# A change to a kernel

A Trainium2 kernel in raw Bass. Each change is traced through the code before it is run; then its result is given, and at the end why.

## The inputs

From the reference program:

~~~python
kernel_name = 'mk_gps_d1_gnn_r8_0c1124'
~~~

The reference program's inputs, by name, type and shape:

~~~text
x: float32 [2500, 512]
src: int32 [80000]
dst: int32 [80000]
L0_gnn_W_e: float32 [8, 512, 64]
L0_gnn_W_r: float32 [8, 512, 64]
L0_gnn_a: float32 [8, 320]
L0_mix_W_in: float32 [512, 512]
L0_mix_b_in: float32 [512]
L0_mix_Wq: float32 [64, 32]
L0_mix_Wk: float32 [64, 32]
L0_mix_Wv: float32 [64, 64]
L0_mix_W_out: float32 [512, 512]
L0_mix_b_out: float32 [512]
L0_ffn_gate_w: float32 [8, 512]
L0_ffn_w1: float32 [8, 256, 512]
L0_ffn_w2: float32 [8, 512, 256]
L0_ffn_w3: float32 [8, 256, 512]
L0_ffn_sw1: float32 [256, 512]
L0_ffn_sw2: float32 [512, 256]
~~~

## The kernel

This version passes the check below. Parts that the changes do not touch are left out, as marked.

~~~python
import concourse.bass as bass
from concourse import mybir
from contextlib import ExitStack
F32 = mybir.dt.float32
BF16 = mybir.dt.bfloat16
I32 = mybir.dt.int32
ALU = mybir.AluOpType
ACT = mybir.ActivationFunctionType
AX = mybir.AxisListType
N, E, F, HEADS, D = 2500, 80000, 512, 8, 64
SLICE, EXPERTS, INNER = 32, 8, 256
P = 128
# ... lines 13 to 15 left out
GROUP = 2
GE = GROUP * P
# ... lines 18 to 22 left out
ST = GROUPS * GROUP
# ... lines 24 to 39 left out
R = D // KF
PARTS = 3
EW = F + HEADS
BIG = 1e38
SMALLEST = 1e-15
def linker(eng, sem, base=0):
# ... lines 46 to 52 left out
def DS(start, size):
    return bass.ds(start, size)
def at_least(eng, sem, value):
    if value > 0:
        eng.wait_ge(sem, value)
def in_turns(turns, steps, bufs):
    groups = min(turns * bufs, MAX_GROUPS)
    for n in range(groups + max(behind for behind, _ in steps)):
# ... lines 61 to 72 left out
def clear_semaphores(nc, sems):
    with nc.Block() as block:
        @block.gpsimd
        def _(pool):
# ... lines 77 to 79 left out
def sort_and_project(nc, a, const, edge, vectors, mix, group_block, merged, x_sb, parts_space, tab_v, tab_e, tab_k, tab_q, tab_wv, parts, source_terms, local_ids):
    ident, ones, eps, row, rowb, identb, tri, col = (const[k] for k in ("ident", "ones", "eps", "row", "rowb", "identb", "tri", "col"))
    with ExitStack() as ctx:
# ... lines 83 to 87 left out
        def sem(name):
            sems.append(ctx.enter_context(nc.semaphore(name)))
            return sems[-1]
        WIDE = ROW_SETS * P
        space = sb("head_space", [P, 3 * KF * F + 2 * KF * HEADS + HEADS * D + 2 * EDGE_COLS + 3 * WIDE + WIDE // 2 + ST])
# ... lines 93 to 105 left out
        a_row = of_parts(HEADS * 5 * D).rearrange("p (h i d) -> p h i d", h=HEADS, d=D)
        half_prd = of_space(HEADS * D).rearrange("p (h d) -> p h d", h=HEADS)
# ... lines 108 to 122 left out
        row_of = of_space(ST).rearrange("p (v j) -> p v j", j=GROUP)
# ... lines 124 to 130 left out
        wqk2, wv2 = sb("wqk2", [P, 4 * SLICE]), sb("wv2", [P, 2 * D])
# ... lines 132 to 181 left out
        rows_out, kt_out, qt_out = ([sem(f"{n}_out{h}") for h in range(2)] for n in ("rows", "kt", "qt"))
# ... lines 183 to 197 left out
        def _(sp):
            sp.dma_start(src_i, a["src"].rearrange("(p t) -> p t", t=EDGE_COLS)).then_inc(edges_in, 16)
            sp.dma_start(dst_i, a["dst"].rearrange("(p t) -> p t", t=EDGE_COLS)).then_inc(edges_in, 16)
# ... lines 201 to 204 left out
            for tile, part in ((a_abs, 3), (prd, 4)):
                for h in range(HEADS):
                    sp.dma_start(tile[h * R:(h + 1) * R, :], a["L0_gnn_a"][h, part * D:(part + 1) * D].rearrange("(c r) -> r c", r=R),
# ... lines 208 to 237 left out
        def _(pool):
# ... lines 239 to 251 left out
            def a_part(i):
                return a_row[:, :, i, :].unsqueeze(2).broadcast_to([P, HEADS, KF, D])
# ... lines 254 to 290 left out
        def _(dve):
# ... lines 292 to 300 left out
            rows = [late[:, h * WIDE:(h + 1) * WIDE] for h in range(2)]
            v.memset(rows[0][:, EDGE_COLS:WIDE], float(PAD_RECORD))
# ... lines 303 to 314 left out
            link(v.scalar_tensor_tensor(rows[0][:, 0:EDGE_COLS], src_i, float(KEY), dst_i, ALU.mult, ALU.add))
            place = [0]
            def row_steps(h, sets):
                width = sets * P
                while h > 1:
                    h //= 2
                    low, out = (one[:, 0:width].rearrange("p (n w h) -> p n w h", w=2, h=h) for one in (rows[place[0]], rows[1 - place[0]]))
                    link(order(low[:, :, 0, :], low[:, :, 1, :], out[:, :, 0, :], out[:, :, 1, :]))
                    place[0] = 1 - place[0]
            for k in range(1, ROW_BITS + 1):
                h = 1 << (k - 1)
                low, out = (one.rearrange("p (n w h) -> p n w h", w=2, h=h) for one in (rows[place[0]], rows[1 - place[0]]))
# ... lines 327 to 365 left out
            def count_below():
                for n, x in enumerate((0, P - 1)):
                    ins = v.tensor_tensor(below[:, n, :, :], final[:, :, x].unsqueeze(1).broadcast_to([P, NB, ROW_SETS]),
                                          limit[:, :].unsqueeze(2).broadcast_to([P, NB, ROW_SETS]), ALU.is_lt)
                link(ins)
                v.tensor_reduce(below_sum[:, :, :], below[:, :, :, :], AX.X, ALU.add).then_inc(below_set, 1)
            def table():
# ... lines 373 to 380 left out
                link(v.tensor_tensor(passed[:, :, :], v_iota[:, :].unsqueeze(2).broadcast_to([P, V_SETS, NB - 1]),
                                     v_start[:, 1:NB].unsqueeze(1).broadcast_to([P, V_SETS, NB - 1]), ALU.is_ge))
                v.tensor_tensor(shift_step[:, 0:NB - 1], shift[:, 1:NB], shift[:, 0:NB - 1], ALU.subtract)
                link(v.tensor_reduce(block_of[:, :], passed[:, :, :], AX.X, ALU.add))
                link(v.tensor_tensor(moved[:, :, :], passed[:, :, :], shift_step[:, 0:NB - 1].unsqueeze(1).broadcast_to([P, V_SETS, NB - 1]), ALU.mult))
# ... lines 386 to 388 left out
                link(v.tensor_scalar(group_of[:, :], group_of[:, :], float(WIDE // GROUP - 1), None, ALU.min))
# ... lines 390 to 393 left out
            def picks():
                dve.wait_ge(spread_done, 1)
                for j in range(GROUP):
                    ins = v.tensor_scalar(row_of[:, :, j], ps_mirror[:, 0:GROUPS], float(GROUP), float(j), ALU.mult, ALU.add)
# ... lines 398 to 403 left out
            def split_keys():
# ... lines 405 to 410 left out
                v.scalar_tensor_tensor(local_b[:, :, :], block_of[0:V_ROWS, :].unsqueeze(2).broadcast_to([V_ROWS, V_SETS, GE]), -float(L), source_of[:, :, :], ALU.mult, ALU.add)
                link(v.tensor_scalar(source_i, key_i, KEY.bit_length() - 1, None, ALU.logical_shift_right))
                v.tensor_scalar(edge["dst"][:, :], key_i, KEY - 1, None, ALU.bitwise_and)
                link(v.tensor_copy(source, source_i))
                v.scalar_tensor_tensor(edge["local"][:, :].rearrange("p (v j) -> p v j", j=GROUP), block_row[:, :].unsqueeze(2).broadcast_to([P, GROUPS, GROUP]),
                                       -float(L), source.rearrange("p (v j) -> p v j", j=GROUP), ALU.mult, ALU.add).then_inc(map_done, 1)
# ... lines 417 to 436 left out
            def shift_q(t):
# ... lines 438 to 442 left out
                v.tensor_tensor(q_exp[:, :, :], q, q_max[:, :].unsqueeze(2).broadcast_to([L, HEADS, SLICE]), ALU.subtract).then_inc(q_shifted, 1)
# ... lines 444 to 456 left out
            def soften_q(t):
# ... lines 458 to 462 left out
                v.tensor_tensor(q_soft[t % 2][:, :].rearrange("p (h s) -> p h s", h=HEADS), q_exp[:, :, :],
                                q_inv[:, :].unsqueeze(2).broadcast_to([L, HEADS, SLICE]), ALU.mult).then_inc(q_set, 1)
# ... lines 465 to 523 left out
        def _(pe):
# ... lines 525 to 538 left out
            for c in range(KF):
                half = c % 2 * D
                t_.matmul(ps_sq[0:1, c * 2 * SLICE:(c + 1) * 2 * SLICE], b_in_col[:, c:c + 1], wqk2[:, 0:2 * SLICE], start=True, stop=True)
                t_.matmul(ps_sq[half:half + D, 256 + c // 2:257 + c // 2], wqk2[:, 2 * SLICE:4 * SLICE], b_in_col[:, c:c + 1], start=True, stop=True)
# ... lines 543 to 587 left out
            def pick_keys():
# ... lines 589 to 592 left out
                for c in range(V_SETS):
                    for j in range(GROUP):
                        place = ps_mirror[0:V_ROWS, c * GE + j * P:c * GE + (j + 1) * P] if c < 2 else ps_plain[0:V_ROWS, 1024 - GE + j * P:1024 - GE + (j + 1) * P]
                        for s in range(ROW_SETS):
                            wanted = pick[:, s, :].rearrange("p (v j) -> p v j", j=GROUP)[:, c * V_ROWS:(c + 1) * V_ROWS, j]
# ... lines 598 to 663 left out
        def _(act):
# ... lines 665 to 667 left out
            for h in range(2):
                act.dma_start(wqk2[h * D:(h + 1) * D, h * SLICE:(h + 1) * SLICE], a["L0_mix_Wq"]).then_inc(mix_in, 16)
                act.dma_start(wqk2[h * D:(h + 1) * D, (2 + h) * SLICE:(3 + h) * SLICE], a["L0_mix_Wk"]).then_inc(mix_in, 16)
                act.dma_start(wv2[h * D:(h + 1) * D, h * D:(h + 1) * D], a["L0_mix_Wv"]).then_inc(mix_in, 16)
            act.dma_start(b_in_col[:, :], a["L0_mix_b_in"].rearrange("(k p) -> p k", p=P), allow_slow_non_contiguous=True).then_inc(mix_in, 16)
            act.dma_start(a_row, a["L0_gnn_a"].rearrange("h (c d) -> h c d", d=D).partition_broadcast(P)).then_inc(a_in, 16)
# ... lines 674 to 739 left out
            for t in range(NB):
# ... lines 741 to 757 left out
                sc.copy(row_e[0:L, t % 2, :].rearrange("p (h x) -> p h x", h=HEADS)[:, :, 0:D], ps_he[0:L, :].rearrange("p (h d) -> p h d", h=HEADS)).then_inc(he_kept, 1)
# ... lines 759 to 784 left out
def score_edges(nc, a, const, edge, vectors, group_block, tab_v, parts, source_terms, scores, merged, keys, keys_in, local_ids):
    ident, row, col = const["ident"], const["row"], const["col"]
    BUFS, RING, TURN = 3, 6, 12
    ID_GROUPS, ID_SETS = 4, 3
    PAIRS, MARKS, TURNED, SET = 3, 7, 3, P // (GROUP * HEADS)
    assert GROUPS % SET == 0 and SET % 2 == 0
    TURNS = GROUPS // TURN
    assert TURNS * TURN == GROUPS and GROUP == 2 and ID_GROUPS * ID_SETS == TURN
    HALF = EW // 2
    KEYS_APART = GROUPS // 2 // (HEADS + 1)
    with ExitStack() as ctx:
# ... lines 796 to 799 left out
        def sem(name):
            return ctx.enter_context(nc.semaphore(name))
        def sbs(name, shape, dt=F32):
            return [sb(f"{name}{h}", shape, dt) for h in range(BUFS)]
        rows = [sb(f"rows_v{q}", [P, GROUP, EW]) for q in range(RING)]
# ... lines 805 to 808 left out
        terms = [sb(f"edge_terms{m}", [P, HEADS, SET * GROUP]) for m in range(2)]
# ... lines 810 to 821 left out
        gathered = [sem(f"gathered{h}") for h in range(RING)]
# ... lines 823 to 836 left out
        def _(sp):
# ... lines 838 to 847 left out
            for n in range(MAX_GROUPS // 2):
# ... lines 849 to 855 left out
                if ends_set(2 * n + 1):
# ... lines 857 to 860 left out
                    for h in range(HEADS):
                        sp.dma_start(scores[PARTS * HEADS + h, k * SET * GE:(k * SET + size) * GE].rearrange("(t e) -> t e", e=P),
                                     score[u % BUFS][h * SET * GROUP:(h * SET + size) * GROUP, 0:P]).then_inc(score_out[u % BUFS], 16)
# ... lines 864 to 867 left out
        def _(pool):
            for n in range(MAX_GROUPS):
                q = n % RING
                if n >= RING:
                    pool.wait_ge(collected, n - RING + 1)
                    pool.wait_ge(turned, n - RING + 1)
                for j in range(GROUP):
                    tile = n * GROUP + j
                    nc.gpsimd.indirect_dma_start(rows[q][:, j, :], None, tab_v,
                                                 bass.IndirectOffsetOnAxis(ap=edge["dst"][:, tile:tile + 1], axis=0)).then_inc(gathered[q], 16)
        @block.vector
        def _(dve):
            v = nc.vector
            v.memset(zero_scores[:, :], 0.0).then_inc(zeros_set, 1)
            def locate(n, q, turn):
                if n % 2 == 0:
                    pair = n // 2
                    at_least(dve, ids_in[q // ID_GROUPS], turn * 16 + 16)
# ... lines 886 to 889 left out
            def multiply(n, q, turn):
                h = n // 2 % PAIRS
                at_least(dve, abs_set, n // 2 * 2 + 2)
# ... lines 893 to 902 left out
        def _(pe):
            block_of = {}
            def turn_differences(n, q, turn):
                block_of[q] = pe.value_load(group_block[0:1, DS(n, 1)], min_val=0, max_val=NB - 1)
                bank = ps_w[n % TURNED]
                at_least(pe, gathered[q % RING], 16 * GROUP * (n // RING + 1))
                at_least(pe, abs_set, n - TURNED + 1)
                for c in range(KF):
                    for j in range(GROUP):
                        nc.tensor.matmul(bank[:, c, j * P:(j + 1) * P], rows[q % RING][:, j, c * P:(c + 1) * P], ident[:, :], is_transpose=True, start=c % 2 == 0 and j == 0, stop=False, skip_group_check=True)
                at_least(pe, located, n // 2 + 1)
# ... lines 914 to 918 left out
            def add_heads(n, q, turn):
                if n % 2 == 1:
                    pair = n // 2
                    u = use_of(pair)
                    at_least(pe, z_set, n + 1)
                    at_least(pe, score_kept, u - 1)
# ... lines 925 to 931 left out
                if ends_set(n):
                    k = n // SET
                    u = use_of_terms(k)
                    at_least(pe, collected, n + 1)
                    at_least(pe, score_kept, u - 1)
# ... lines 937 to 939 left out
        def _(act):
            sc = nc.scalar
            def fetch_ids(n, q, turn):
                if q % ID_GROUPS == 0:
                    at_least(act, located, (n - TURN + ID_GROUPS) // 2)
                    act.dma_start(ids[q // ID_GROUPS][:, :], local_ids[DS(n, ID_GROUPS), :].rearrange("g x -> (g x)").partition_broadcast(L)).then_inc(ids_in[q // ID_GROUPS], 16)
            def magnitudes(n, q, turn):
                h = n // 2 % PAIRS
                at_least(act, turned, n + 1)
# ... lines 949 to 951 left out
            def collect(n, q, turn):
                if n >= 2 * SET:
                    act.wait_ge(summed, use_of_terms(n // SET - 2) + 1)
                t = n % SET * GROUP
                act.wait_ge(gathered[q % RING], 16 * GROUP * (n // RING + 1))
                sc.copy(terms[n // SET % 2][:, :, t:t + GROUP].rearrange("p h t -> p t h"), rows[q % RING][:, :, F:EW]).then_inc(collected, 1)
            def keep_use(u, height, width):
                act.wait_ge(summed, u + 1)
                at_least(act, score_out[u % BUFS], 16 * stores_before(u))
# ... lines 961 to 967 left out
def softmax_weights(nc, const, scores, keys, keys_in, carry, weights, from_left, sums):
    with ExitStack() as ctx:
        def sb(name, shape, dt=F32):
            return ctx.enter_context(nc.sbuf_tensor(name, shape, dt))
        def sem(name):
            return ctx.enter_context(nc.semaphore(name))
# ... lines 974 to 977 left out
        end_keys, nothing = sb("end_keys", [P, 2]), sb("nothing", [P, 1])
# ... lines 979 to 996 left out
        def _(sp):
# ... lines 998 to 1010 left out
        def _(dve):
# ... lines 1012 to 1030 left out
            v.tensor_copy(ends[:, 0:1], from_left[:, PIECE - 1:PIECE])
            link(v.tensor_copy(ends[:, 1:2], from_right[:, 0:1]))
            dve.sem_inc(ends_set, 1)
            link(v.tensor_tensor(from_right[:, :], from_left[:, :], from_right[:, :], ALU.max))
            dve.sem_inc(left_used, 1)
            dve.wait_ge(pieces_in, 16)
            v.tensor_tensor_scan(state[:, :, 0], pieces[:, :, 2], pieces[:, :, 0], -BIG, ALU.add, ALU.max)
            v.tensor_tensor_scan(state[:, ::-1, 1], pieces[:, ::-1, 3], pieces[:, ::-1, 1], -BIG, ALU.add, ALU.max)
            link(v.memset(carries[:, :, :], -BIG))
            v.tensor_copy(carries[:, 1:CHUNKS, 0], state[:, 0:CHUNKS - 1, 0])
            v.tensor_copy(carries[:, 0:CHUNKS - 1, 1], state[:, 1:CHUNKS, 1]).then_inc(carries_set, 1)
            dve.wait_ge(carry_in, 16)
            for begin, end in stretches:
                at = slice(begin, end)
                link(v.scalar_tensor_tensor(from_right[:, at], in_first[:, at], carry_p[:, 0:1], from_right[:, at], ALU.add, ALU.max))
                link(v.scalar_tensor_tensor(from_right[:, at], in_last[:, at], carry_p[:, 1:2], from_right[:, at], ALU.add, ALU.max))
                v.tensor_tensor(alpha[:, at], alpha[:, at], from_right[:, at], ALU.subtract).then_inc(shifted, 1)
        @block.scalar
        def _(act):
            flat_sums = sums.rearrange("p b f -> p (b f)")
            size = flat_sums.shape[1]
            act.wait_ge(nothing_set, 1)
            nc.scalar.copy(flat_sums[:, PIECE:size], nothing[0:L, 0:1].broadcast_to([L, size - PIECE]))
            act.wait_ge(left_used, 1)
            nc.scalar.copy(flat_sums[:, 0:PIECE], nothing[0:L, 0:1].broadcast_to([L, PIECE]))
            for n, (begin, end) in enumerate(stretches):
                act.wait_ge(shifted, n + 1)
                nc.scalar.activation(alpha[:, begin:end], alpha[:, begin:end], ACT.Exp).then_inc(exped, 1)
                for b, (i, size) in enumerate(batches):
                    if begin <= i * P < end:
                        act.wait_ge(turned[b % 2], b // 2 + 1)
                        turned_batch = ps_t[b % 2][:, 0:size, :].rearrange("p x (h c) -> p c x h", h=HEADS)
                        ins = nc.scalar.copy(weights[:, :, i:i + size, :], turned_batch)
                        ins.then_inc(kept[b % 2], 1)
        @block.tensor
        def _(pe):
            for b, (i, size) in enumerate(batches):
                pe.wait_ge(exped, i // STRETCH + 1)
                if b >= 2:
                    pe.wait_ge(kept[b % 2], b // 2)
                for x in range(size):
                    ins = nc.tensor.transpose(ps_t[b % 2][:, x, :], alpha[:, (i + x) * P:(i + x + 1) * P], const["ident"][:, :])
                ins.then_inc(turned[b % 2], 1)
def gather_messages(nc, a, const, edge, mix, group_block, weights, tab_e, sums, x_sb, tab_k, tab_q, tab_wv):
    row, col, ones, ident = (const[k] for k in ("row", "col", "ones", "ident"))
    MIX_FROM, MIX_EVERY = 16, 6
    KEYS_DONE = MIX_FROM + MIX_EVERY * NB
    ROWS_FROM = KEYS_DONE + 20
    assert ROWS_FROM + MIX_EVERY * NB + 6 <= MAX_GROUPS
    BUFS, SUMS, RING, TURN, MARKS, LAID = 3, 2, 6, 12, 4, 28
    TURNS = GROUPS // TURN
    HALF = EW // 2
    assert TURNS * TURN == GROUPS and TURN == 2 * RING and TURN % MARKS == 0
    with ExitStack() as ctx:
        def sb(name, shape, dt=F32):
            return ctx.enter_context(nc.sbuf_tensor(name, shape, dt))
        def sem(name):
            return ctx.enter_context(nc.semaphore(name))
        rows = [sb(f"rows_e{q}", [P, GROUP, EW]) for q in range(RING)]
        messages = [sb(f"messages{h}", [P, GROUP, EW]) for h in range(BUFS)]
        onehot = [sb(f"node_onehot{h}", [P, GROUP, L]) for h in range(MARKS)]
        ps_sum = [ctx.enter_context(nc.psum_tensor(f"ps_sum{h}", [L, 2, 512], F32)) for h in range(SUMS)]
        PAIR = GROUP * HEADS
        ps_beside = ctx.enter_context(nc.psum_tensor("ps_beside", [P, 512], F32))
        laid = ps_beside[:, 0:LAID * PAIR]
        TILES = 3
        kt, qt = ([sb(f"{n}_in{h}", [P, 2, L]) for h in range(TILES)] for n in ("kt", "qt"))
        k_rows, xn = [sb(f"k_rows{h}", [L, 2 * P]) for h in range(2)], [sb(f"xn_again{h}", [L, F]) for h in range(2)]
        kxn, kxn_t, kvw, kv_t = sb("kxn", [P, 2, F]), sb("kxn_t", [P, 2, KF, P]), sb("kvw", [P, 2, F]), sb("kv_t", [P, 2, 2, P])
        w_v, w_out, b_out_row = sb("w_v", [P, KF, F]), sb("w_out", [P, KF, F]), sb("b_out_row", [1, F])
        k_sums, k_sum, k_inv = sb("k_sums", [P, 2, NB]), sb("k_sum", [P, 2]), sb("k_inv", [P, 2])
        first_row, above, same_head, first_head = sb("first_row", [P, 2, 2]), sb("above", [P, 2, P]), sb("same_head", [P, 2, P]), sb("first_head", [1, P])
        ps_acc = [ctx.enter_context(nc.psum_tensor(f"ps_acc{g}", [P, F], F32)) for g in range(2)]
        ps_mix = ctx.enter_context(nc.psum_tensor("ps_mix", [P, F], F32))
        row_banks = (ps_mix, ps_acc[0], ps_acc[1])
        mix_names = ("k_exped", "k_summed", "k_done", "k_kept", "xk_set", "kxn_added", "kxn_set", "kxn_turned", "kxn_kept", "kv_done", "kv_set", "kvw_done", "kvw_kept", "mix_done", "mix_added", "mix_link")
        m = {n: sem(n) for n in mix_names}
        kt_in, qt_in, w_in = [sem(f"kt_in{h}") for h in range(TILES)], [sem(f"qt_in{h}") for h in range(TILES)], sem("mix_w_in")
        def mix_tile(n, begin, after):
            t, left = divmod(n - begin - after, MIX_EVERY)
# ... lines 1111 to 1117 stand in the diff
        def _(sp):
            sp.dma_start(w_v[:, :, :].rearrange("p k f -> p (k f)"), tab_wv).then_inc(w_in, 16)
            sp.dma_start(w_out[:, :, :], a["L0_mix_W_out"].rearrange("(k p) f -> p k f", p=P)).then_inc(w_in, 16)
            sp.dma_start(b_out_row[:, :], a["L0_mix_b_out"].rearrange("(o f) -> o f", o=1)).then_inc(w_in, 16)
            for t in range(NB):
                if t >= TILES:
                    sp.wait_ge(m["k_done"], t - TILES + 1)
                    sp.wait_ge(m["k_summed"], t - TILES + 1)
                sp.dma_start(kt[t % TILES][:, :, :].rearrange("p g n -> p (g n)"), tab_k[t * P:(t + 1) * P, :]).then_inc(kt_in[t % TILES], 16)
            for t in range(NB):
                if t >= TILES:
                    sp.wait_ge(m["mix_done"], t - TILES + 1)
                sp.dma_start(qt[t % TILES][:, :, :].rearrange("p g n -> p (g n)"), tab_q[t * P:(t + 1) * P, :]).then_inc(qt_in[t % TILES], 16)
        @block.gpsimd
# ... lines 1132 to 1143 stand in the diff
            def weigh(n, q, turn):
                h = q % BUFS
# ... lines 1146 to 1156 stand in the diff
                at_least(dve, added, n)
                total = sums[:, DS(b, 1), :].rearrange("p o (i x) -> p (o i) x", i=2)
                v.tensor_tensor(total, ps_sum[q % SUMS][:, :, 0:HALF], total, ALU.add).then_inc(added, 1)
            link = linker(dve, m["mix_link"])
            def mark_heads():
                v.tensor_scalar(first_row[:, 0, 0:1], col[:, 0:1], float(D), float(SLICE), ALU.is_ge, ALU.mult)
                v.tensor_scalar(first_head[:, :], row[0:1, :], float(SLICE), None, ALU.is_lt)
                link(v.tensor_scalar(first_row[:, 0, 1:2], col[:, 0:1], float(D), float(SLICE), ALU.is_ge, ALU.mult))
                v.tensor_scalar(first_row[:, 0, 1:2], first_row[:, 0, 1:2], float(2 * SLICE), None, ALU.add)
                link(v.tensor_scalar(first_row[:, 1, 0:1], first_row[:, 0, 0:1], float(SLICE), None, ALU.add))
                link(v.tensor_scalar(first_row[:, 1, 1:2], first_row[:, 0, 1:2], float(SLICE), None, ALU.add))
                for c in range(2):
                    ins = v.tensor_scalar(above[:, c, :], row[:, :], first_row[:, 0, c:c + 1], None, ALU.is_ge)
                link(ins)
                for c in range(2):
                    ins = v.scalar_tensor_tensor(same_head[:, c, :], row[:, :], first_row[:, 1, c:c + 1], above[:, c, :], ALU.is_lt, ALU.mult)
                link(ins)
            def sum_and_normalize(t):
                dve.wait_ge(m["k_exped"], t + 1)
                v.tensor_reduce(k_sums[:, :, t], kt[t % TILES][:, :, :], AX.X, ALU.add).then_inc(m["k_summed"], 1)
                if t >= 2:
                    dve.wait_ge(m["kxn_added"], t - 1)
                v.tensor_scalar(xn[t % 2][:, :].rearrange("n (k p) -> n k p", k=KF), x_sb[:, t, :].rearrange("n (p k) -> n k p", k=KF),
                                mix["moments"][:, t, 0:1], mix["rstd"][:, t:t + 1], ALU.subtract, ALU.mult).then_inc(m["xk_set"], 1)
            def divide():
                dve.wait_ge(m["k_summed"], NB)
                link(v.tensor_reduce(k_sum[:, :], k_sums[:, :, :], AX.X, ALU.add))
                link(v.reciprocal(k_inv[:, :], k_sum[:, :]))
                dve.wait_ge(m["kxn_added"], NB)
                for g in range(2):
                    v.tensor_scalar(kxn[:, g, :], ps_acc[g][:, :], k_inv[:, g:g + 1], None, ALU.mult).then_inc(m["kxn_set"], 1)
            def keep_kv():
                dve.wait_ge(m["kv_done"], 2)
                for g in range(2):
                    for c in range(2):
                        ins = v.scalar_tensor_tensor(kv_t[:, g, c, :], ps_mix[:, (2 * g + c) * P:(2 * g + c + 1) * P], mix["bv_col"][:, 2 * g + c:2 * g + c + 1], same_head[:, c, :], ALU.add, ALU.mult)
                ins.then_inc(m["kv_set"], 1)
            def add_mix(t):
                dve.wait_ge(m["mix_done"], t + 1)
                v.tensor_tensor(x_sb[:, t, :], row_banks[t % 3][0:L, :], x_sb[:, t, :], ALU.add).then_inc(m["mix_added"], 1)
            def mix_step(n, q, turn):
                t = mix_tile(n, MIX_FROM, 1)
                if t is not None:
                    sum_and_normalize(t)
                t = mix_tile(n, ROWS_FROM, 3)
                if t is not None:
                    add_mix(t)
                if n == MIX_FROM - 2:
                    mark_heads()
                elif n == KEYS_DONE + 3:
                    divide()
                elif n == KEYS_DONE + 13:
                    keep_kv()
            in_turns(TURNS, ((0, weigh), (1, add_up), (1, mix_step)), TURN)
        @block.tensor
# ... lines 1212 to 1220 stand in the diff
                ins.then_inc(summed, 1)
            def turn_k(t):
                pe.wait_ge(m["k_exped"], t + 1)
                at_least(pe, m["k_kept"], t)
                for g in range(2):
                    ins = nc.tensor.transpose(ps_mix[0:L, g * P:(g + 1) * P], kt[t % TILES][:, g, :], ident[:, :])
                ins.then_inc(m["k_done"], 1)
            def add_kxn(t):
                pe.wait_ge(m["k_kept"], t + 1)
                pe.wait_ge(m["xk_set"], t + 1)
                for g in range(2):
                    ins = nc.tensor.matmul(ps_acc[g][:, :], k_rows[t % 2][:, g * P:(g + 1) * P], xn[t % 2][:, :], start=t == 0, stop=t == NB - 1)
                ins.then_inc(m["kxn_added"], 1)
            def turn_kxn(g):
                pe.wait_ge(m["kxn_set"], 2)
                for k in range(KF):
                    ins = nc.tensor.transpose(ps_acc[g][:, k * P:(k + 1) * P], kxn[:, g, k * P:(k + 1) * P], ident[:, :])
                ins.then_inc(m["kxn_turned"], 1)
            def project_kv(g):
                pe.wait_ge(m["kxn_kept"], 2)
                pe.wait_ge(w_in, 48)
                for c in range(2):
                    for k in range(KF):
                        ins = nc.tensor.matmul(ps_mix[:, (2 * g + c) * P:(2 * g + c + 1) * P], w_v[:, k, (2 * g + c) * P:(2 * g + c + 1) * P], kxn_t[:, g, k, :], start=k == 0, stop=k == KF - 1)
                ins.then_inc(m["kv_done"], 1)
            def project_out(g):
                pe.wait_ge(m["kv_set"], 1)
                if g == 0:
                    nc.tensor.matmul(ps_acc[0][:, :], first_head[:, :], b_out_row[:, :], start=True, stop=False)
                for c in range(2):
                    ins = nc.tensor.matmul(ps_acc[g][:, :], kv_t[:, g, c, :], w_out[:, 2 * g + c, :], start=g == 1 and c == 0, stop=c == 1)
                ins.then_inc(m["kvw_done"], 1)
            def mix_row(t):
                pe.wait_ge(m["kvw_kept"], 1)
                pe.wait_ge(qt_in[t % TILES], 16 * (t // TILES + 1))
                at_least(pe, m["mix_added"], t - 2)
                for g in range(2):
                    ins = nc.tensor.matmul(row_banks[t % 3][0:L, :], qt[t % TILES][:, g, :], kvw[:, g, :], start=g == 0, stop=g == 1)
                ins.then_inc(m["mix_done"], 1)
            def mix_step(n, q, turn):
                t = mix_tile(n, MIX_FROM, 1)
                if t is not None:
                    turn_k(t)
                t = mix_tile(n, MIX_FROM, 3)
                if t is not None:
                    add_kxn(t)
                t = mix_tile(n, ROWS_FROM, 0)
                if t is not None:
                    mix_row(t)
                if KEYS_DONE + 5 <= n < KEYS_DONE + 7:
                    turn_kxn(n - KEYS_DONE - 5)
                elif KEYS_DONE + 9 <= n < KEYS_DONE + 11:
                    project_kv(n - KEYS_DONE - 9)
                elif KEYS_DONE + 15 <= n < KEYS_DONE + 17:
                    project_out(n - KEYS_DONE - 15)
            in_turns(TURNS, ((0, add_edges), (0, mix_step)), TURN)
        @block.scalar
        def _(act):
            sc = nc.scalar
            def lay_weights(n, q, turn):
                if n % LAID == 0:
                    size = min(LAID, MAX_GROUPS - n)
                    at_least(act, messages_set, n)
                    sc.copy(laid[:, 0:size * PAIR], tile_weights[:, n * GROUP:(n + size) * GROUP, :].rearrange("p j h -> p (j h)")).then_inc(weights_laid, 1)
            def distances(n, q, turn):
                at_least(act, summed, n - MARKS + 1)
                for j in range(GROUP):
                    tile = n * GROUP + j
                    ins = sc.activation(onehot[q % MARKS][:, j, :], row[:, 0:L], ACT.Abs, bias=edge["local"][:, tile:tile + 1], scale=-1.0)
                ins.then_inc(distance_set, 1)
            def marks(n, q, turn):
                at_least(act, distance_set, n + 1)
                one = onehot[q % MARKS][:, :, :].rearrange("p j l -> p (j l)")
                sc.activation(one, one, ACT.Relu, bias=ones[:, 0:1], scale=-1.0).then_inc(onehot_set, 1)
            def exp_k(t):
                act.wait_ge(kt_in[t % TILES], 16 * (t // TILES + 1))
                for g in range(2):
                    ins = sc.activation(kt[t % TILES][:, g, :], kt[t % TILES][:, g, :], ACT.Exp, bias=mix["k_max"][:, g:g + 1])
                ins.then_inc(m["k_exped"], 1)
            def keep_k(t):
                act.wait_ge(m["k_done"], t + 1)
                at_least(act, m["kxn_added"], t - 1)
                sc.copy(k_rows[t % 2][:, :], ps_mix[0:L, 0:2 * P]).then_inc(m["k_kept"], 1)
            def mix_step(n, q, turn):
                t = mix_tile(n, MIX_FROM, 0)
                if t is not None:
                    exp_k(t)
                t = mix_tile(n, MIX_FROM, 2)
                if t is not None:
                    keep_k(t)
                if KEYS_DONE + 7 <= n < KEYS_DONE + 9:
                    g = n - KEYS_DONE - 7
                    act.wait_ge(m["kxn_turned"], g + 1)
                    sc.copy(kxn_t[:, g, :, :].rearrange("p k n -> p (k n)"), ps_acc[g][:, :]).then_inc(m["kxn_kept"], 1)
                elif n == KEYS_DONE + 18:
                    act.wait_ge(m["kvw_done"], 2)
                    for g in range(2):
                        ins = sc.copy(kvw[:, g, :], ps_acc[g][:, :])
                    ins.then_inc(m["kvw_kept"], 1)
            in_turns(TURNS, ((0, lay_weights), (0, distances), (1, marks), (1, mix_step)), TURN)
def route_and_share(nc, a, const, ffn, x_sb, sums, spare, raw_space, idle, tokens, tab_x, tab_r, residual_out, experts_in):
    ident, tri, ones, row, eps = (const[k] for k in ("ident", "tri", "ones", "row", "eps"))
    IH = INNER // P
    BOUNDS = (0, 1) + tuple(range(4, NB + 1, 4))
    NC = len(BOUNDS) - 1
    STAGED = 4
    HG = EXPERTS + INNER
    LOW = 14
    LISTED_AT = 1
    HALF_BITS = 6
    assert BOUNDS[NC] == NB
    with ExitStack() as ctx:
        def sb(name, shape, dt=F32):
            return ctx.enter_context(nc.sbuf_tensor(name, shape, dt))
        def ps(name, shape):
            return ctx.enter_context(nc.psum_tensor(name, shape, F32))
        def sem(name):
            return ctx.enter_context(nc.semaphore(name))
        rest = raw_space[:, 0:STAGED * F]
        staged = [rest[0:L, h * F:(h + 1) * F] for h in range(STAGED)]
        in_place = rest[0:L, 0:NB * P // 2].bitcast(BF16).rearrange("p (t x) -> p t x", t=NB)
        in_tile = idle[0][0:L, 0:NB * TOKEN_TILES].rearrange("p (t c) -> p t c", t=NB)
        halves_in_tile = idle[1][0:L, 0:NB * TOKEN_TILES].bitcast(BF16).rearrange("p (t i c) -> p t i c", t=NB, i=2)
        xn2_t = [one[:, 0:KF * L].rearrange("p (k n) -> p k n", k=KF) for one in idle]
        hid_low = sb("hidden_low", [L, LOW, HG])
        hid_high = spare[0:L, 0:(NB - LOW) * HG].rearrange("p (t c) -> p t c", c=HG)
        shared_t = [sb(f"shared_t{h}", [P, IH, L]) for h in range(2)]
        inverse = sb("inverse", [L, NB * HEADS])
        stats, moments = sb("stats2", [L, NB, 6]), sb("moments2", [L, NB, 2])
        deviation, rstd = sb("deviation2", [L, NB]), sb("rstd2", [L, NB])
        logits = sb("logits", [L, NB, EXPERTS])
        best, chosen = sb("best_logit", [L, NB]), sb("chosen", [L, NB])
        is_best, candidate = sb("is_best", [L, NB, EXPERTS]), sb("candidate", [L, NB, EXPERTS])
        far = sb("far_iota", [L, EXPERTS])
        routed, running, ahead = sb("routed", [L, NB, EXPERTS]), sb("running", [L, NB, EXPERTS]), sb("ahead_tiles", [L, NB, EXPERTS])
        zeros = sb("zeros_nb", [L, NB])
        tiles_i, tiles_f = sb("tiles_i", [L, EXPERTS], I32), sb("tiles_f", [L, EXPERTS])
        tile_end, tile_start = sb("tile_end", [L, EXPERTS]), sb("tile_start", [L, EXPERTS])
        slot_f, slot_i = sb("token_slot_f", [L, NB]), sb("token_slot", [L, NB], I32)
        place_i, place_f = sb("place_i", [L, 2, NB], I32), sb("place_f", [L, 2, NB])
        half_i, half_f = sb("half_i", [L, 2, NB], I32), sb("half_f", [L, 2, NB])
        listed, unused = sb("listed", [P, TOKEN_TILES]), sb("unused", [P, TOKEN_TILES])
        tile_cmp, tile_sum = sb("tile_cmp", [1, TOKEN_TILES, EXPERTS]), sb("tile_sum", [1, TOKEN_TILES])
        tile_iota = sb("tile_iota", [1, TOKEN_TILES])
        ids = sb("token_ids", [L, NB], I32)
        ps_xt = [ps(f"ps_xt2{h}", [P, F]) for h in range(2)]
# ... lines 1367 to 1380 left out
        def _(sp):
# ... lines 1382 to 1390 left out
        def _(pool):
# ... lines 1392 to 1403 left out
        def _(dve):
# ... lines 1405 to 1407 left out
            link(v.tensor_scalar(inverse[:, :], by_heads[:, :, D], 1e-16, None, ALU.add))
# ... lines 1409 to 1411 left out
            def share_out(c):
                heads = slice(BOUNDS[c] * HEADS, BOUNDS[c + 1] * HEADS)
                by_head = by_heads[:, heads, 0:D]
                link(v.tensor_tensor(by_head, by_head, inverse[:, heads].unsqueeze(2).broadcast_to([L, len(tiles(c)) * HEADS, D]), ALU.mult))
            def add_up(c):
                at = slice(BOUNDS[c], BOUNDS[c + 1])
                one = x_sb[:, at, :].rearrange("p b (h d) -> p (b h) d", d=D)
                link(v.tensor_tensor(one, one, by_heads[:, BOUNDS[c] * HEADS:BOUNDS[c + 1] * HEADS, 0:D], ALU.add))
# ... lines 1420 to 1447 left out
            iota = row[0:L, 0:EXPERTS].unsqueeze(1).broadcast_to(shape)
# ... lines 1449 to 1454 left out
            link(v.tensor_tensor(is_best[:, :, :], logits[:, :, :], best[:, :].unsqueeze(2).broadcast_to(shape), ALU.is_equal))
            link(v.tensor_scalar(is_best[:, :, :], is_best[:, :, :], -float(EXPERTS), None, ALU.mult))
            link(v.tensor_tensor(candidate[:, :, :], is_best[:, :, :], far[:, :].unsqueeze(1).broadcast_to(shape), ALU.add))
            link(v.tensor_reduce(chosen[:, :], candidate[:, :, :], AX.X, ALU.min))
            link(v.tensor_tensor(routed[:, :, :], iota, chosen[:, :].unsqueeze(2).broadcast_to(shape), ALU.is_equal))
# ... lines 1460 to 1469 left out
            link(v.tensor_tensor(tile_cmp[:, :, :], tile_iota[:, :].unsqueeze(2).broadcast_to([1, TOKEN_TILES, EXPERTS]),
                                 tile_start[0:1, :].unsqueeze(1).broadcast_to([1, TOKEN_TILES, EXPERTS]), ALU.is_ge))
# ... lines 1472 to 1474 left out
            link(v.tensor_tensor(candidate[:, :, :], ps_slot.rearrange("p (t e) -> p t e", e=EXPERTS),
                                 tile_start[:, :].unsqueeze(1).broadcast_to(shape), ALU.add))
# ... lines 1477 to 1484 left out
            v.tensor_tensor(in_place, row[0:L, :].unsqueeze(1).broadcast_to([L, NB, P]), place_f[:, 1, :].unsqueeze(2).broadcast_to([L, NB, P]), ALU.is_equal)
            link(v.tensor_tensor(in_tile, row[0:L, 0:TOKEN_TILES].unsqueeze(1).broadcast_to([L, NB, TOKEN_TILES]),
                                 place_f[:, 0, :].unsqueeze(2).broadcast_to([L, NB, TOKEN_TILES]), ALU.is_equal))
            for i in range(2):
                ins = v.tensor_tensor(halves_in_tile[:, :, i, :], in_tile, half_f[:, i, :].unsqueeze(2).broadcast_to([L, NB, TOKEN_TILES]), ALU.mult)
# ... lines 1490 to 1505 left out
        def _(pe):
# ... lines 1507 to 1562 left out
        def _(act):
# ... lines 1564 to 1603 left out
def run_experts(nc, const, ffn, tokens, tab_x, tab_r, residual_out, experts_in, out):
    ident = const["ident"]
    LAST = TOKEN_TILES - 1
    with ExitStack() as ctx:
# ... lines 1608 to 1611 left out
        def sem(name):
            return ctx.enter_context(nc.semaphore(name))
        rows, residual = sb("token_rows", [P, F]), sb("residual", [P, F])
# ... lines 1615 to 1617 left out
        names = "gathered residual_in turned kept up_done tanh_set gated hidden_set h_turned h_kept y_done y_set y_out".split()
# ... lines 1619 to 1621 left out
        def _(pool):
            for t in range(TOKEN_TILES + 3):
                if t < TOKEN_TILES:
                    pool.wait_ge(s["turned"], t + 1)
                    nc.gpsimd.indirect_dma_start(rows[:, :], None, tab_x, bass.IndirectOffsetOnAxis(ap=tokens["id"][:, t:t + 1], axis=0)).then_inc(s["gathered"], 16)
# ... lines 1627 to 1630 left out
                if 2 <= t <= TOKEN_TILES + 1:
                    nc.gpsimd.indirect_dma_start(residual[:, :], None, tab_r, bass.IndirectOffsetOnAxis(ap=tokens["id"][:, t - 2:t - 1], axis=0)).then_inc(s["residual_in"], 16)
                if t >= 3:
                    nc.gpsimd.indirect_dma_start(out, bass.IndirectOffsetOnAxis(ap=tokens["place"][:, t - 3:t - 2], axis=0), y[:, :], None,
# ... lines 1635 to 1637 left out
        def _(dve):
# ... lines 1639 to 1661 left out
        def _(pe):
# ... lines 1663 to 1665 left out
            def turn(t):
                pe.wait_ge(s["gathered"], t * 16 + 16)
                pe.wait_ge(s["kept"], t + 1)
                for k in range(KF):
                    ins = t_.transpose(ps_t[:, k * P:(k + 1) * P], rows[:, k * P:(k + 1) * P], ident[:, :])
# ... lines 1671 to 1706 left out
        def _(act):
# ... lines 1708 to 1732 left out
def program(nc, a, out):
# ... lines 1734 to 1741 left out
    with ExitStack() as ctx:
        def sb(name, shape, dt=F32):
            return ctx.enter_context(nc.sbuf_tensor(name, shape, dt))
        def sem(name):
            return ctx.enter_context(nc.semaphore(name))
        const = make_constants(nc, sb)
        edge = {"dst": sb("edge_dst", [P, ST], I32), "local": sb("edge_local", [P, ST])}
# ... lines 1749 to 1760 left out
        sort_and_project(nc, a, const, edge, vectors, mix, group_block, merged, x_sb, edge_space[:, :], tab_v, tab_e, tab_k, tab_q, tab_wv, parts, source_terms, local_ids)
# ... lines 1762 to 1766 left out
        with nc.sbuf_tensor("keys", [P, PIECE + 2], I32) as keys:
            score_edges(nc, a, const, edge, vectors, group_block, tab_v, parts, source_terms, scores, merged, keys, keys_in, local_ids)
            softmax_weights(nc, const, scores, keys, keys_in, carry, weights, sums_space[:, 0:PIECE], sums)
        gather_messages(nc, a, const, edge, mix, group_block, weights, tab_e, sums, x_sb, tab_k, tab_q, tab_wv)
# ... lines 1771 to 1773 left out
        idle = [edge["local"][:, :], edge["dst"][:, :].bitcast(F32)]
# ... lines 1775 to 1779 left out
_INS = ['x', 'src', 'dst', 'L0_gnn_W_e', 'L0_gnn_W_r', 'L0_gnn_a', 'L0_mix_W_in', 'L0_mix_b_in', 'L0_mix_Wq',
        'L0_mix_Wk', 'L0_mix_Wv', 'L0_mix_W_out', 'L0_mix_b_out']
def lay_out(inputs, np):
# ... lines 1783 to 1786 left out
    up = np.concatenate([turned('L0_ffn_w1'), turned('L0_ffn_w3')], axis=2)
    gate_up = np.concatenate([turned('L0_ffn_gate_w'), turned('L0_ffn_sw1')], axis=1)
    down = np.moveaxis(chunks(turned('L0_ffn_w2')), 2, 1)
    laid = {name: inputs[name] for name in _INS}
    laid.update(up=chunks(up), gate_up=chunks(gate_up), down=down, shared_down=chunks(turned('L0_ffn_sw2')))
# ... lines 1792 to 1807 left out
~~~

## The check

Each version is built for the chip and then run in the instruction-level simulator with its race detector on. The run must end, and the outputs must be finite and agree with the reference within bounds. A version can fail by a data race, a semaphore race, a deadlock, NaN or inf, wrong values, a read of memory that it has not written, or a refusal by the build. The simulator fills memory that was never written with NaN and refuses most reads of bytes that still belong to an earlier tile.

## Change 1, to the kernel above

~~~diff
--- before.py
+++ after.py
@@ -1111,7 +1111,7 @@
             return t if left == 0 and 0 <= t < NB else None
         weights_laid, distance_set, onehot_set = sem("weights_laid"), sem("distance_set"), sem("onehot_set")
         messages_set, summed, added = (sem(n) for n in ("messages_set", "e_summed", "e_added"))
-        gathered = [sem(f"e_gathered{q}") for q in range(RING)]
+        gathered = [[sem(f"e_gathered{q}_{j}") for j in range(GROUP)] for q in range(RING)]
         tile_weights = weights.rearrange("p c i h -> p (c i) h")
         block = ctx.enter_context(nc.Block())
         @block.sync
@@ -1132,12 +1132,12 @@
         def _(pool):
             for n in range(MAX_GROUPS):
                 q = n % RING
-                if n >= RING:
-                    pool.wait_ge(messages_set, n - RING + 1)
                 for j in range(GROUP):
                     tile = n * GROUP + j
+                    if n >= RING:
+                        pool.wait_ge(messages_set, (n - RING) * GROUP + j + 1)
                     nc.gpsimd.indirect_dma_start(rows[q][:, j, :], None, tab_e,
-                                                 bass.IndirectOffsetOnAxis(ap=edge["dst"][:, tile:tile + 1], axis=0)).then_inc(gathered[q], 16)
+                                                 bass.IndirectOffsetOnAxis(ap=edge["dst"][:, tile:tile + 1], axis=0)).then_inc(gathered[q][j], 16)
         @block.vector
         def _(dve):
             v = nc.vector
@@ -1146,11 +1146,13 @@
                 if n % LAID == 0:
                     at_least(dve, weights_laid, n // LAID + 1)
                 at_least(dve, summed, n - BUFS + 1)
-                at_least(dve, gathered[q % RING], 16 * GROUP * (n // RING + 1))
                 of_group = laid[:, n % LAID * PAIR:(n % LAID + 1) * PAIR]
-                v.tensor_tensor(messages[h][:, :, :].rearrange("p j (h x) -> p (j h) x", h=HEADS),
-                                rows[q % RING][:, :, :].rearrange("p j (h x) -> p (j h) x", h=HEADS),
-                                of_group.unsqueeze(2).broadcast_to([P, PAIR, D + 1]), ALU.mult).then_inc(messages_set, 1)
+                for j in range(GROUP):
+                    of_tile = of_group[:, j * HEADS:(j + 1) * HEADS]
+                    at_least(dve, gathered[q % RING][j], 16 * (n // RING + 1))
+                    v.tensor_tensor(messages[h][:, j, :].rearrange("p (h x) -> p h x", h=HEADS),
+                                    rows[q % RING][:, j, :].rearrange("p (h x) -> p h x", h=HEADS),
+                                    of_tile.unsqueeze(2).broadcast_to([P, HEADS, D + 1]), ALU.mult).then_inc(messages_set, 1)
             def add_up(n, q, turn):
                 b = dve.value_load(group_block[0:1, DS(n, 1)], min_val=0, max_val=NB - 1)
                 at_least(dve, summed, n + 1)
@@ -1212,9 +1214,9 @@
         def _(pe):
             def add_edges(n, q, turn):
                 at_least(pe, onehot_set, n + 1)
-                at_least(pe, messages_set, n + 1)
                 at_least(pe, added, n - SUMS + 1)
                 for j in range(GROUP):
+                    at_least(pe, messages_set, n * GROUP + j + 1)
                     for half in range(2):
                         ins = nc.tensor.matmul(ps_sum[q % SUMS][:, half, 0:HALF], onehot[q % MARKS][:, j, :], messages[q % BUFS][:, j, half * HALF:(half + 1) * HALF],
                                                start=j == 0, stop=j == GROUP - 1)
~~~

### Trace

1. The diff, hunk by hunk.
   - `gathered` changes from 6 semaphores to 6 × 2, indexed `[q][j]`.
   - Pool loop: the `messages_set` wait moves inside the `j` loop with target `(n - RING) * GROUP + j + 1`. Each gather into `rows[q][:, j, :]` increments `gathered[q][j]`.
   - Vector `weigh`: one multiply over `[P, PAIR, D + 1]` becomes two over `[P, HEADS, D + 1]`. Each waits on its own `gathered[q % RING][j]`, and each increments `messages_set` by 1. It reads `rows`, reads PSUM `laid`, and writes `messages[h]`.
   - Tensor `add_edges`: the single wait `messages_set, n + 1` becomes `n * GROUP + j + 1` before each tile's matmuls.

2. Unit of `messages_set`. Before, group n brought it to n + 1. Now tile (n, j) brings it to 2n + j + 1, so groups 0 to n are complete at 2n + 2. Every reader has to be in tiles. The printed readers are Pool's gather loop, `add_edges`, and, on the Scalar engine, `lay_weights` with `at_least(act, messages_set, n)`. The last is not in the diff.

3. Shapes of the new multiply. EW is 512 + 8 = 520, which is 8 × 65, so `"p (h x) -> p h x"` with h=8 gives x = 65 = D + 1. `of_group` is 16 columns of `laid`, and `of_tile` takes columns 0:8 or 8:16, unsqueezed to [P, 8, 65]. The order (j, h) matches the `"p j h -> p (j h)"` layout that `lay_weights` writes. One input is in PSUM and one in SBUF; the Trainium skill's PSUM page allows a VectorE instruction one PSUM tensor input. The operands are legal.

4. Gather semaphores. Group n, slot q = n % 6: each tile's DMA adds 16 to its own semaphore, and use number n // 6 needs 16 · (n // 6 + 1). For n = 0, 16; for n = 6, 32. Can two DMAs be in flight on one semaphore? For n = 6, j = 0 Pool waits for `messages_set` ≥ 1, which is the multiply of tile (0, 0), and that multiply itself waited for 16. For n = 6, j = 1 it waits for 2. So the earlier increment has been consumed before the next DMA is issued. A middle trip, n = 100, j = 1, waits for 94 · 2 + 2 = 190, exactly the count after tile (94, 1). The old bytes have been read before they are replaced.

5. Tensor side. For n = 0: 1 before tile 0, 2 before tile 1. For n = 50: 101 and 102. The count fits the new unit. `summed` still rises once per group, after the second tile's last matmul, so `at_least(dve, summed, n - BUFS + 1)` still protects `messages[h]`: for n = 3 it needs group 0 summed. No cycle appears: tile 0's matmul may start before tile 1's multiply, and that multiply waits on its gather and on older groups.

6. Now `lay_weights`. It runs for n % 28 == 0 and overwrites `laid`, columns 0:448 of the single tensor `ps_beside`. At n = 28 its guard waits for `messages_set` ≥ 28. Formerly 28 meant that groups 0 to 27 had all been multiplied, the last readers of the old contents. Now 28 is reached by tile (13, 1), so the guard covers groups 0 to 13 only. Groups 14 to 27 read `laid` columns 224 to 447 in the same PSUM bank. Is this guard backed up by another wait?

7. Other waits on the Scalar queue ahead of `lay_weights(28)`. `distances(27)` precedes it with `at_least(act, summed, n - MARKS + 1)`, that is `summed` ≥ 24. That means `add_edges(23)` is done, which needed messages up to count 48, so groups 0 to 23 have been multiplied. Groups 24 to 27 are not covered. `marks(26)` waits for `distance_set`, raised by the Scalar engine itself. `mix_step` around here: `keep_k(1)` comes at n = 24 (24 − 16 − 2 = 6, so t = 1) and waits for `k_done` ≥ 2, raised by `turn_k(1)` at n = 23 on the Tensor queue, after `add_edges(23)`. `exp_k(1)` comes at n = 22 and waits for a load. `kxn_added` ≥ t − 1 asks for still less. None reaches group 24.

8. From the Vector side, `weigh(28)` waits for `weights_laid` ≥ 2, which orders the new reads after the overwrite, not the overwrite after the old reads. `weigh(24)` to `weigh(27)` wait on `summed`, `gathered` and, at n = 0 only, the first `weights_laid`. Their reads of `laid[:, 384:448]` therefore have no order against the Scalar copy into columns 0:448. The engines run independently and synchronise only through semaphores. The outcome is an unordered write and read of the same PSUM bytes on two engines, and a same-bank ACT write against DVE read is what the PSUM page of the Trainium skill calls a collision.

9. Is it possible in time too? Scalar may pass `summed` ≥ 24 while DVE still waits for gathers of group 24 and later; nothing stops the copy from landing first, after which groups 24 to 27 take weights of groups 52 to 55. The same holds at n = 56 (`summed` ≥ 52, groups 52 to 55 open) and at later multiples of 28.

10. Remaining places. `added` and `onehot` counts are untouched. Six extra semaphores are a small growth; the total cannot be formed from the printed lines. No SBUF or PSUM allocation changes.

11. Weighing. The gather split, the Pool targets and the Tensor targets are consistent. `lay_weights` keeps a count in groups on a semaphore that counts tiles, and the nearest other wait leaves the last four groups of every block of 28 unordered against the overwrite of `laid`. Wrong weights would follow on some schedules, but the missing order exists on all of them, so the race detector is expected to report a data race on `ps_beside` first.

Verdict before the run: it fails with a data race (chance of passing: 4 in 100).

### Result

The version failed with a data race.

~~~text
PsumBankConflict: PSUM bank conflict (core 0): Activation WRITE(ps_beside) and the earlier DVE READ(ps_beside) both use PSUM bank 4, partitions 0-31, and nothing orders them: the earlier instruction is DVE instruction #2030 and engine Activation is only synchronized with DVE instructions through #2022.
Prior Instruction I-53299 : DVE TensorTensor wait:S[e_gathered1_1]>=80 out=[dt.float32@messages1_set+520:[[1040, 128], [1, 520]]] in=[dt.float32@rows_e1_set+520:[[1040, 128], [1, 520]], dt.float32@ps_beside_set+408:[[512, 128], [1, 8], [0, 65]]] op=AluOpType.mult  update:S[messages_set]++1
Current Instruction I-63607 : ACT TensorCopy wait:S[messages_set]>=28 out=[dt.float32@ps_beside_set:[[512, 128], [1, 448]]] in=[dt.float32@edge_space_set+10848:[[15776, 128], [1, 448]]]  update:S[weights_laid]++1
~~~

## Trying a fix

Step 6 found it: the message's ACT TensorCopy with `wait:S[messages_set]>=28` is `lay_weights` at n = 28. The DVE read at `ps_beside` offset 408 is group 25, tile 1 (25 · 16 + 8), one of the groups 24 to 27 that step 7 leaves open. The guard must count tiles: n · GROUP.

~~~diff
--- before.py
+++ after.py
@@ -1283,5 +1283,5 @@
                 if n % LAID == 0:
                     size = min(LAID, MAX_GROUPS - n)
-                    at_least(act, messages_set, n)
+                    at_least(act, messages_set, n * GROUP)
                     sc.copy(laid[:, 0:size * PAIR], tile_weights[:, n * GROUP:(n + size) * GROUP, :].rearrange("p j h -> p (j h)")).then_inc(weights_laid, 1)
             def distances(n, q, turn):
~~~

At n = 28 the guard becomes 56, which tile (27, 1) reaches, so every old read of `laid` precedes the copy; n = 0 still waits for nothing. Multiplies up to group 27 need only marks and sums of older groups, already issued ahead of the copy on the Scalar queue, as the kernel before the change required, so no cycle should form. The other printed readers of `messages_set` already count tiles. The left-out lines and the split gather semaphores leave a small risk. Chance of passing: 93 in 100.

The patched version passed the check.

The run confirms that a guard in tiles closes the race; no chip run was made. The patch cures the fault, restoring the order that the kernel had before the change, and the gather split stays. No other printed wait on `messages_set` needs mending. The forecast's "need only marks and sums of older groups" is false: each multiply also waits for its own gather. That no cycle forms rested on a guess at the left-out body of `in_turns`.

## Why change 1 failed

The deciding rule comes from the code: the target of a wait must be counted in the unit of the increments, unless another wait or an explicit drain gives the same order. Before the change each group raised `messages_set` once, so `at_least(act, messages_set, n)` meant that groups 0 to n − 1 had been multiplied. A chip could be harmed too (not run). The Trainium skill's PSUM page says a ScalarE write against a VectorE read in one bank and quadrant at the same time raises `PSUM_COLLISION`, and a late multiply could also take a later block's weights.

The trace in hindsight. The forecast before the first run was right. Steps 6 to 8 decided it. Step 9 is partly false: at n = 54 `keep_k(6)` waits for `k_done` ≥ 7, raised by `turn_k(6)` at n = 53 after `add_edges(53)` on the Tensor queue, so before n = 56 groups 52 and 53 are ordered and only 54 and 55 stay open. Step 11's "last four groups of every block of 28" is therefore too wide; at n = 28, where the run failed, it holds.

The result settles that the read by tile 1 of group 25 was unordered against the copy, as step 8 said of groups 24 to 27. Step 9's wrong weights were not observed.

To carry over. When an instruction is split so that a semaphore rises more often per group, list every wait on that semaphore, those on engines outside the diff included, and recompute each target in the new unit.
